# A change to a kernel

A Trainium2 kernel in raw Bass. Each change is traced through the code before it is run; then its result is given, and at the end why.

## The inputs

From the reference program:

~~~python
kernel_name = 'mk_sandwich_d1_jaxref_r4_f4a655'
~~~

The reference program's inputs, by name, type and shape:

~~~text
L0_attn_x: float32 [4, 1024, 256]
L0_attn_norm_w: float32 [256]
L0_attn_in_proj_w: float32 [256, 1024]
L0_attn_conv_w: float32 [512, 1, 4]
L0_attn_dt_w: float32 [512, 512]
L0_attn_dt_b: float32 [512]
L0_attn_A_log: float32 [512, 16]
L0_attn_B_w: float32 [512, 16]
L0_attn_C_w: float32 [512, 16]
L0_attn_D_skip: float32 [512]
L0_attn_out_proj_w: float32 [512, 256]
L0_ffn_gate_w: float32 [256, 8]
L0_ffn_Wg: float32 [8, 256, 704]
L0_ffn_Wu: float32 [8, 256, 704]
L0_ffn_Wd: float32 [8, 704, 256]
L0_ffn_Sg: float32 [256, 352]
L0_ffn_Su: float32 [256, 352]
L0_ffn_Sd: float32 [352, 256]
~~~

## The kernel

This version passes the check below. Parts that the changes do not touch are left out, as marked.

~~~python
from contextlib import ExitStack
import concourse.bass as bass
from concourse import mybir
F32 = mybir.dt.float32
I32 = mybir.dt.int32
U32 = mybir.dt.uint32
ALU = mybir.AluOpType
ACT = mybir.ActivationFunctionType
AX = mybir.AxisListType
P = 128
DM = 256
DI = 512
NS = 16
TAPS = 4
E = 8
TOPK = 2
FI = 704
SI = 352
NTOK = 4096
CH = 512
NCH = NTOK // CH
J = CH // P
KD = DM // P
ND = DI // P
SLOTS = NS * ND
CAP = NTOK + P
NT = NTOK * TOPK // P + E - 1
RW = DM + 8
TOK, P1, P2, I1 = DM, DM + 1, DM + 2, DM + 3
SPARE = E * CAP
EPS_LN = 1e-5
EPS_RMS = 1e-6
SIT = [(t * P, min(P, SI - t * P)) for t in range((SI + P - 1) // P)]
FIT = [(t * P, min(P, FI - t * P)) for t in range((FI + P - 1) // P)]
NSI = len(SIT)
FH = FI // 2
LOGEXP = "natural_log_exp_and_others"
LEAD = {"xnT0": 61, "xnT1": 62}
PROJ = {"gate0": 0, "gate1": 2, "gate2": 9, "gate3": 11, "inner0": 13, "inner1": 15, "inner2": 17, "inner3": 19,
        "cv0": 21, "cv1": 24, "cv2": 27, "cv3": 30, "bT": 33, "dt0": 36, "bc": 38, "dt1": 40, "dt2": 44, "dt3": 49}
POST = {"y0": 4, "y1": 6, "y2": 7, "y3": 8, "out0": 10, "out1": 16, "xfT0": 47, "xfT1": 48, "logit": 51, "sg0": 52, "sg1": 54, "sg2": 56,
        "su0": 57, "rank": 58, "su1": 59, "su2": 63, "sd0": SLOTS + 3, "sd1": SLOTS + 5}
POST_END = SLOTS + 12
NA, NH, NQ = 2, 2, 3
THIRD = (0, 1, 2, 2)
AHEAD_ACT, AHEAD_POOL, AHEAD_ROW = NA - 1, 3, 12
NR = NB = 4
def bank_table():
    turn = []
    for loop in range(-2, NCH + 2):
        for k in range(SLOTS):
            for names, c, slot in ((POST, loop - 2, SLOTS + k), (PROJ, loop + 1, k), (POST, loop - 1, k), (LEAD, loop + 2, k)):
                turn += [(name, c) for name, at in names.items() if at == slot and 0 <= c < NCH]
    return {use: (i % NQ, i // NQ + 1) for i, use in enumerate(turn)}
PLACE = bank_table()
def build(nc, x, norm_w, in_proj_w, conv_w, dt_w, dt_b, A_log, B_w, C_w, D_skip, out_proj_w,
# ... lines 57 to 59 left out
    x1_d = nc.dram_tensor("x1_scratch", (NTOK, DM), F32).ap()
    sh_d = nc.dram_tensor("sum_scratch", (NTOK + P, DM), F32).ap()
    xs_d = nc.dram_tensor("expert_in_scratch", (SPARE + E * P, RW), F32).ap()
    b_d = nc.dram_tensor("b_scratch", (NCH * NS, CH), F32).ap()
    with ExitStack() as top:
        def sem(name):
            return top.enter_context(nc.semaphore(name))
        def sbp(name, shape, dt=F32):
            return top.enter_context(nc.sbuf_tensor(name, shape, dt))
        ident = sbp("ident", [P, P])
# ... lines 70 to 77 left out
def newton(e, s_in, s_chain, s_out, c, m, v, r, t, nm):
    n = 4 * c
    e.wait_ge(s_in, c + 1)
    e.tensor_scalar(nm[:], m[:, :, 0], -1.0, None, ALU.mult)
    e.tensor_tensor(t[:], r[:], r[:], ALU.mult).then_inc(s_chain, 1)
    e.wait_ge(s_chain, n + 1)
    e.tensor_tensor(t[:], t[:], v[:], ALU.mult).then_inc(s_chain, 1)
    e.wait_ge(s_chain, n + 2)
    e.tensor_scalar(t[:], t[:], -0.5, 1.5, ALU.mult, ALU.add).then_inc(s_chain, 1)
    e.wait_ge(s_chain, n + 3)
    e.tensor_tensor(r[:], r[:], t[:], ALU.mult).then_inc(s_chain, 1)
    e.wait_ge(s_chain, n + 4)
    e.tensor_tensor(nm[:], nm[:], r[:], ALU.mult).then_inc(s_out, 1)
def phase1(nc, sem, x_rows, norm_w, in_proj_w, conv_w, dt_w, dt_b, A_log, B_w, C_w, D_skip,
           out_proj_w, gate_w, Sg, Su, Sd, b_d, x1_d, sh_d, xs_d, ident, base, padi, iota_e, te, tab):
    with ExitStack() as ctx:
        def sb(name, shape, dt=F32):
            return ctx.enter_context(nc.sbuf_tensor(name, shape, dt))
        def bank(name):
            return ctx.enter_context(nc.psum_tensor(name, [P, 512], F32))
# ... lines 98 to 108 left out
        dskip = sb("dskip", [P, ND])
# ... lines 110 to 128 left out
        xc = [sb(f"xc{i}", [P, ND, CH]) for i in range(2)]
# ... lines 130 to 137 left out
        hs = sb("hs", [P, 2, CH])
        yT = [sb(f"yT{i}", [P, J, DI]) for i in range(2)]
# ... lines 140 to 172 left out
        tif = sb("tif", [P, NT + 1])
        ge = sb("ge", [P, NT + 1, E])
        gn = sb("gn", [1, NT + 1, E])
        tr = sb("tr", [1, NT + 1])
        tp = sb("tp", [1, NT + 1])
        iop = sb("iop", [P, 1], I32)
        iopf = sb("iopf", [P, 1])
        padf = sb("padf", [P, E])
        zro = sb("zro", [P, RW])
        bA = [bank(f"bA{i}") for i in range(NA)]
        bH = [bank(f"bH{i}") for i in range(NH)]
        bY = bank("bY")
        A = [bank(f"A{i}") for i in range(NQ)]
        full = [sem(f"full{i}") for i in range(NQ)]
        free = [sem(f"free{i}") for i in range(NQ)]
        s_w = sem("s_w"); s_w2 = sem("s_w2"); s_c = sem("s_c"); s_id = sem("s_id"); s_cst = sem("s_cst"); s_an = sem("s_an")
        s_x = sem("s_x"); s_p0v = sem("s_p0v"); s_p0r = sem("s_p0r"); s_p0n = sem("s_p0n"); s_xn = sem("s_xn")
        s_ln = sem("s_ln"); s_sil = sem("s_sil"); s_ssil = sem("s_ssil"); s_dt = sem("s_dt"); s_u = sem("s_u")
        s_bb = sem("s_bb"); s_bs = sem("s_bs"); s_bl = [sem(f"s_bl{i}") for i in range(NR)]; s_a = sem("s_a"); s_scan = sem("s_scan")
        s_ht = sem("s_ht"); s_y = sem("s_y"); s_hl = sem("s_hl")
        s_xr = sem("s_xr"); s_o1 = sem("s_o1"); s_o2 = sem("s_o2"); s_o3 = sem("s_o3"); s_x1 = sem("s_x1")
        s_l1 = sem("s_l1"); s_l2 = sem("s_l2"); s_l3 = sem("s_l3"); s_xf = sem("s_xf"); s_x1s = sem("s_x1s")
        s_hd = sem("s_hd"); s_ex = sem("s_ex"); s_ln0 = sem("s_ln0"); s_ln1 = sem("s_ln1"); s_ln2 = sem("s_ln2")
        s_cx = sem("s_cx"); s_nx = sem("s_nx"); s_co = sem("s_co"); s_no = sem("s_no"); s_cl = sem("s_cl"); s_nl = sem("s_nl")
        s_cr = sem("s_cr"); s_cp = sem("s_cp"); s_te = sem("s_te"); s_on = sem("s_on"); s_rt = sem("s_rt"); s_hs = sem("s_hs"); s_ya = sem("s_ya"); s_y0 = sem("s_y0")
        s_m = sem("s_m"); s_e2 = sem("s_e2"); s_pos = sem("s_pos"); s_sc = sem("s_sc"); s_shs = sem("s_shs")
        s_pad = sem("s_pad"); s_padd = sem("s_padd"); s_z = sem("s_z"); s_tk = sem("s_tk")
        def at(name, c):
            return A[PLACE[name, c][0]]
        def fullsem(name, c):
            return full[PLACE[name, c][0]]
        def freesem(name, c):
            return free[PLACE[name, c][0]]
        def room(e, name, c):
            b, n = PLACE[name, c]
            if n > 1:
                e.wait_ge(free[b], n - 1)
        def filled(e, name, c):
            b, n = PLACE[name, c]
            e.wait_ge(full[b], n)
        def emptied(e, name, c):
            b, n = PLACE[name, c]
            e.wait_ge(free[b], n)
        def summed(e, m):
            if m % J:
                e.wait_ge(s_y, (J - 1) * (m // J) + m % J)
            else:
                e.wait_ge(s_hs, m // J + 1)
        def rows_of(d, c):
            return d[c * CH:(c + 1) * CH, :].rearrange("(j p) d -> p j d", p=P)
        def sp_lead(e, k, c):
            if k == 44:
                if c:
                    e.wait_ge(s_xn, J * c)
                e.dma_start(xp[:], rows_of(x_rows, c)).then_inc(s_x, 16)
        def sp_proj(e, k, c):
            if k == 37:
                emptied(e, "bT", c)
                e.dma_start(b_d[c * NS:(c + 1) * NS, :], bT[0:NS, :]).then_inc(s_bs, 16)
        def sp_post(e, k, c):
            if k == 1:
                e.dma_start(xr[:], rows_of(x_rows, c)).then_inc(s_xr, 16)
            if k == 35:
                e.wait_ge(s_x1, c + 1)
                e.dma_start(rows_of(x1_d, c), xr[:]).then_inc(s_x1s, 16)
            if k == SLOTS - 1:
                e.wait_ge(s_xf, J * (c + 1))
                e.wait_ge(s_x1s, 16 * (c + 1))
        def sp_row(e, c, n):
            if n == 0:
                e.wait_ge(s_bs, 16 * (c + 1))
            used = c * SLOTS + (n - NR) * ND + ND
            if used > 0:
                e.wait_ge(s_bb, used)
            e.dma_start(br[:, n % NR, :], b_d[c * NS + n:c * NS + n + 1, :].broadcast_to([P, CH])).then_inc(s_bl[n % NR], 16)
        def sp_main(e, c, k):
            if k % ND == 0:
                n = k // ND + AHEAD_ROW // ND
                if n < NS:
                    sp_row(e, c, n)
                elif c + 1 < NCH:
                    sp_row(e, c + 1, n - NS)
        def spare_rows(e):
            e.wait_ge(s_id, 3)
            e.dma_start(sh_d[NTOK:NTOK + P, :], zro[:, 0:DM]).then_inc(s_z, 16)
            for x_ in range(E):
                e.dma_start(xs_d[SPARE + x_ * P:SPARE + (x_ + 1) * P, :], zro[:]).then_inc(s_z, 16)
        def late_weights(e):
            e.dma_start(w_dt[:], dt_w.rearrange("(k p) n -> p k n", p=P)).then_inc(s_w2, 16)
            e.dma_start(w_out[:], out_proj_w.rearrange("(k p) n -> p k n", p=P)).then_inc(s_w2, 16)
            e.dma_start(w_gt[:], gate_w.rearrange("(k p) n -> p k n", p=P)).then_inc(s_w2, 16)
            e.dma_start(w_sg[:], Sg.rearrange("(k p) n -> p k n", p=P)).then_inc(s_w2, 16)
            e.dma_start(w_su[:], Su.rearrange("(k p) n -> p k n", p=P)).then_inc(s_w2, 16)
            for t, (i0, n) in enumerate(SIT):
                e.dma_start(w_sd[0:n, t, :], Sd[i0:i0 + n, :]).then_inc(s_w2, 16)
        def pe_lead(e, k, c):
            for h in range(KD):
                b = f"xnT{h}"
                if k == LEAD[b]:
                    e.wait_ge(s_xn, J * (c + 1))
                    room(e, b, c)
                    for j in range(J):
                        i = e.transpose(at(b, c)[:, j * P:(j + 1) * P], xn[:, j, h * P:(h + 1) * P], ident[:])
                    i.then_inc(fullsem(b, c), 1)
        def pe_proj(e, k, c):
            xcs = xc[c % 2]
            for d in range(ND):
                b = f"gate{d}"
                q = k - PROJ[b]
                if 0 <= q < KD:
                    if q == 0:
                        room(e, b, c)
                        if d == 0:
                            emptied(e, "xnT1", c)
                    i = e.matmul(at(b, c)[:], w_in[:, q, DI + d * P:DI + (d + 1) * P], xnT[:, q, :], start=(q == 0), stop=(q == KD - 1))
                    if q == KD - 1:
# ... lines 289 to 291 left out
                if 0 <= q < KD:
# ... lines 293 to 295 left out
                    if q == KD - 1:
                        i.then_inc(fullsem(b, c), 1)
                b = f"cv{d}"
                for q in range(TAPS):
                    if k == PROJ[b] + THIRD[q]:
                        if q == 0:
                            room(e, b, c)
                            e.wait_ge(s_hd, c + 1)
                            emptied(e, f"inner{d}", c)
                        i = e.matmul(at(b, c)[:], w_tap[:, d, q, :], xin[:, d, q:q + CH], start=(q == 0), stop=(q == TAPS - 1))
                        if q == TAPS - 1:
                            i.then_inc(fullsem(b, c), 1)
            for q in range(ND):
                if k == PROJ["bT"] + THIRD[q]:
                    if q == 0:
                        room(e, "bT", c)
                        emptied(e, "cv3", c)
                    i = e.matmul(at("bT", c)[0:2 * NS, :], w_bc[:, q, :], xcs[:, q, :], start=(q == 0), stop=(q == ND - 1))
                    if q == ND - 1:
                        i.then_inc(fullsem("bT", c), 1)
            for m in range(ND):
                b = f"dt{m}"
                q = k - PROJ[b]
                if 0 <= q < ND:
                    if q == 0:
                        room(e, b, c)
                        if m == 0:
                            emptied(e, "cv3", c)
                    i = e.matmul(at(b, c)[:], w_dt[:, q, m * P:(m + 1) * P], xcs[:, q, :], start=(q == 0), stop=(q == ND - 1))
                    if q == ND - 1:
                        i.then_inc(fullsem(b, c), 1)
            if k == PROJ["bc"]:
                room(e, "bc", c)
                emptied(e, "bT", c)
                for j in range(J):
                    i = e.transpose(at("bc", c)[:, j * 2 * NS:(j + 1) * 2 * NS], bT[:, j * P:(j + 1) * P], ident[0:2 * NS, 0:2 * NS])
                i.then_inc(fullsem("bc", c), 1)
        def pe_post(e, k, c):
            par = c % 2
            for d in range(ND):
                b = f"y{d}"
                if k == POST[b]:
                    e.wait_ge(s_y, (J - 1) * NS * (c + 1))
                    e.wait_ge(s_y0, c + 1)
                    room(e, b, c)
                    for j in range(J):
                        i = e.transpose(at(b, c)[:, j * P:(j + 1) * P], yT[par][:, j, d * P:(d + 1) * P], ident[:])
                    i.then_inc(fullsem(b, c), 1)
            for h in range(2):
                b = f"out{h}"
                for q in range(2 * ND):
                    if k == POST[b] + q // 2:
                        if q == 0:
                            room(e, b, c)
                            if h == 0:
                                emptied(e, "y3", c)
                        j, kk = 2 * h + q // ND, q % ND
                        i = e.matmul(at(b, c)[:, (j % 2) * DM:(j % 2 + 1) * DM], xc[par][:, kk, j * P:(j + 1) * P], w_out[:, kk, :],
                                     start=(kk == 0), stop=(kk == ND - 1))
                        if q == 2 * ND - 1:
                            i.then_inc(fullsem(b, c), 1)
            for h in range(KD):
                b = f"xfT{h}"
                if k == POST[b]:
                    e.wait_ge(s_xf, J * (c + 1))
                    room(e, b, c)
                    for j in range(J):
                        i = e.transpose(at(b, c)[:, j * P:(j + 1) * P], xf[:, j, h * P:(h + 1) * P], ident[:])
                    i.then_inc(fullsem(b, c), 1)
            if k == POST["logit"]:
                room(e, "logit", c)
                emptied(e, "xfT1", c)
                for j in range(J):
                    for h in range(KD):
                        i = e.matmul(at("logit", c)[:, j * E:(j + 1) * E], xfT[:, h, j * P:(j + 1) * P], w_gt[:, h, :], start=(h == 0), stop=(h == KD - 1))
                i.then_inc(fullsem("logit", c), 1)
            for t, (i0, n) in enumerate(SIT):
                b = f"sg{t}"
                q = k - POST[b]
                if 0 <= q < KD:
# ... lines 376 to 380 left out
            if k == POST["rank"]:
                e.wait_ge(s_m, c + 1)
                room(e, "rank", c)
                m = mm_[:].rearrange("p j e -> p (j e)")
                e.matmul(at("rank", c)[:, 0:(J + 1) * E], below[:], m, start=True, stop=False)
                for q in range(1, J + 1):
                    i = e.matmul(at("rank", c)[:, q * E:(J + 1) * E], ones[:], m[:, 0:(J + 1 - q) * E], start=False, stop=(q == J))
                i.then_inc(fullsem("rank", c), 1)
            for t, (i0, n) in enumerate(SIT):
# ... lines 390 to 397 left out
            for h in range(2):
                b = f"sd{h}"
                for q in range(2):
                    if k == POST[b] + q:
                        if q == 0:
                            room(e, b, c)
                            if h == 0:
                                emptied(e, "su2", c)
                        j = 2 * h + q
                        for t, (i0, n) in enumerate(SIT):
                            i = e.matmul(at(b, c)[:, q * DM:(q + 1) * DM], sgs[0:n, t, j * P:(j + 1) * P], w_sd[0:n, t, :],
                                         start=(t == 0), stop=(t == NSI - 1))
                        if q == 1:
                            i.then_inc(fullsem(b, c), 1)
        def pe_main(e, c, k):
            n, d = divmod(k, ND)
            g = c * SLOTS + k
            if g < ND:
                return
            if d == 0:
                e.wait_ge(s_scan, g)
            if g >= ND + NH:
                summed(e, g - ND - NH)
            for q in range(ND):
                i = e.transpose(bH[g % NH][:, q * P:(q + 1) * P], hh[:, (n - 1) % 2, q, d * P:(d + 1) * P], ident[:])
            i.then_inc(s_ht, 1)
        def pe_add(e, c, k):
            n, d = divmod(k, ND)
            q = c * NS + n - 1
            if d != 2 or q < 0:
                return
            e.wait_ge(s_hs, q + 1)
            if q % NS == 0 and q:
                e.wait_ge(s_y0, q // NS)
            e.matmul(bY[:], ident[:], hs[:, q % 2, :], start=(q % NS == 0), stop=(q % NS == NS - 1)).then_inc(s_ya, 1)
        def act_lead(e, k, c):
            if k == 52:
                e.wait_ge(s_p0v, c + 1)
                e.activation(r0[:], va[:], ACT.Ln).then_inc(s_ln0, 1)
                e.wait_ge(s_ln0, c + 1)
                e.activation(r0[:], r0[:], ACT.Exp, scale=-0.5).then_inc(s_p0r, 1)
            if k == 59:
                e.wait_ge(s_p0n, c + 1)
                if c:
                    filled(e, "xnT1", c - 1)
                for j in range(J):
                    e.activation(xn[:, j, :], xp[:, j, :], ACT.Identity, scale=r0[:, j:j + 1], bias=nmr[:, j:j + 1]).then_inc(s_xn, 1)
            for h in range(KD):
                if k == 62 + h:
                    filled(e, f"xnT{h}", c)
                    e.copy(xnT[:, h, :], at(f"xnT{h}", c)[:]).then_inc(freesem(f"xnT{h}", c), 1)
        def act_proj(e, k, c):
            par = c % 2
            for d in range(ND):
                if k == (2, 4, 11, 13)[d]:
                    filled(e, f"gate{d}", c)
                    if d == 0 and c:
                        emptied(e, f"inner{ND - 1}", c - 1)
                    e.copy(sg[:, d, :], at(f"gate{d}", c)[:]).then_inc(freesem(f"gate{d}", c), 1)
            if k == 13:
                emptied(e, "gate3", c)
                e.activation(sg[:].rearrange("p d t -> p (d t)"), sg[:].rearrange("p d t -> p (d t)"), ACT.Silu).then_inc(s_sil, 1)
                e.preload_act_table_set(LOGEXP)
            for d in range(ND):
                if k == (24, 27, 30, 33)[d]:
                    filled(e, f"cv{d}", c)
                    if c >= 2:
                        filled(e, "out1", c - 2)
                    e.copy(xc[par][:, d, :], at(f"cv{d}", c)[:]).then_inc(freesem(f"cv{d}", c), 1)
            if k == 36:
                filled(e, "bT", c)
                if c:
                    e.wait_ge(s_bs, 16 * c)
                e.copy(bT[:], at("bT", c)[0:2 * NS, :]).then_inc(freesem("bT", c), 1)
            if k == 39:
                filled(e, "bc", c)
                if c >= 2:
                    e.wait_ge(s_y, (J - 1) * NS * (c - 1))
                e.copy(bc[par][:].rearrange("p j s -> p (j s)"), at("bc", c)[:, 0:J * 2 * NS]).then_inc(freesem("bc", c), 1)
            for m in range(ND):
                if k == (40, 44, 48, 53)[m]:
                    if m == 0 and c >= 2:
                        e.wait_ge(s_bb, SLOTS * (c - 1))
                    filled(e, f"dt{m}", c)
                    e.activation(u[par][:, m, :], at(f"dt{m}", c)[:], ACT.Relu, bias=b_dt[:, m:m + 1])
                    e.activation(dt[par][:, m, :], at(f"dt{m}", c)[:], ACT.Abs, bias=b_dt[:, m:m + 1]).then_inc(freesem(f"dt{m}", c), 1)
                if k == (41, 45, 49, 54)[m]:
                    emptied(e, f"dt{m}", c)
                    e.activation(dt[par][:, m, :], dt[par][:, m, :], ACT.Exp, scale=-1.0).then_inc(s_ex, 1)
                if k == (42, 46, 50, 55)[m]:
                    e.wait_ge(s_ex, ND * c + m + 1)
                    e.activation(dt[par][:, m, :], dt[par][:, m, :], ACT.Ln, bias=1.0).then_inc(s_ln, 1)
        def act_post(e, k, c):
            for h in range(2):
                if k == (14, 20)[h]:
                    filled(e, f"out{h}", c)
                    if h == 0 and c:
                        e.wait_ge(s_shs, 16 * c)
                    e.copy(on[:, 2 * h:2 * h + 2, :].rearrange("p j d -> p (j d)"), at(f"out{h}", c)[:]).then_inc(freesem(f"out{h}", c), 1)
            if k == 25:
                e.wait_ge(s_o1, c + 1)
                e.activation(r2[:], va2[:], ACT.Ln).then_inc(s_ln1, 1)
                e.wait_ge(s_ln1, c + 1)
                e.activation(r2[:], r2[:], ACT.Exp, scale=-0.5).then_inc(s_o2, 1)
            if k == 32:
                e.wait_ge(s_o3, c + 1)
                for j in range(J):
                    i = e.activation(on[:, j, :], on[:, j, :], ACT.Identity, scale=r2[:, j:j + 1], bias=nmr2[:, j:j + 1])
                i.then_inc(s_on, 1)
            if k == 39:
                e.wait_ge(s_l1, c + 1)
                e.activation(r2[:], va2[:], ACT.Ln).then_inc(s_ln2, 1)
                e.wait_ge(s_ln2, c + 1)
                e.activation(r2[:], r2[:], ACT.Exp, scale=-0.5).then_inc(s_l2, 1)
            if k == 45:
                if c:
                    e.wait_ge(s_sc, 16 * J * TOPK * c)
                e.wait_ge(s_l3, c + 1)
                for j in range(J):
                    e.activation(xf[:, j, 0:DM], xr[:, j, :], ACT.Identity, scale=r2[:, j:j + 1], bias=nmr2[:, j:j + 1]).then_inc(s_xf, 1)
            for h in range(KD):
                if k == 48 + h:
                    filled(e, f"xfT{h}", c)
                    e.copy(xfT[:, h, :], at(f"xfT{h}", c)[:]).then_inc(freesem(f"xfT{h}", c), 1)
            if k == 58:
                e.wait_ge(s_m, c + 1)
                e.activation(e2[:], dif[:], ACT.Exp).then_inc(s_e2, 1)
            for t, (i0, n) in enumerate(SIT):
                if k == (54, 56, 58)[t]:
                    filled(e, f"sg{t}", c)
                    e.copy(sgs[0:n, t, :], at(f"sg{t}", c)[0:n, :]).then_inc(freesem(f"sg{t}", c), 1)
            if k == 58:
                emptied(e, "sg2", c)
                for t, (i0, n) in enumerate(SIT):
                    e.activation(sgs[0:n, t, :], sgs[0:n, t, :], ACT.Silu).then_inc(s_ssil, 1)
                e.preload_act_table_set(LOGEXP)
            for h in range(2):
                if k == SLOTS + (5, 7)[h]:
                    filled(e, f"sd{h}", c)
                    e.wait_ge(s_x1, c + 1)
                    e.copy(sh[:, 2 * h:2 * h + 2, :].rearrange("p j d -> p (j d)"), at(f"sd{h}", c)[:]).then_inc(freesem(f"sd{h}", c), 1)
            if k == SLOTS + 7:
                emptied(e, "sd0", c)
                emptied(e, "sd1", c)
                e.dma_start(rows_of(sh_d, c), sh[:]).then_inc(s_shs, 16)
        def act_decay(e, c, k):
            n, d = divmod(k, ND)
            g = c * SLOTS + k
            if n == 0:
                e.wait_ge(s_dt, ND * c + d + 1)
            if g >= NA:
                e.wait_ge(s_scan, g - NA + 1)
            e.activation(bA[g % NA][:], dt[c % 2][:, d, :], ACT.Exp, scale=a_neg[:, d, n:n + 1]).then_inc(s_a, 1)
        def act_main(e, c, k):
            if k + AHEAD_ACT < SLOTS:
                act_decay(e, c, k + AHEAD_ACT)
            elif c + 1 < NCH:
                act_decay(e, c + 1, k + AHEAD_ACT - SLOTS)
        def act_sum(e, c, k):
            n, d = divmod(k, ND)
            q = c * NS + n - 1
            if d or q < 0:
                return
            e.wait_ge(s_ht, J * q + 1)
            if q >= 2:
                e.wait_ge(s_ya, q - 1)
            if n == 1:
                emptied(e, "bc", c)
            cs = q // NS
            e.activation(hs[:, q % 2, :], bH[(c * SLOTS + k) % NH][:], ACT.Identity, scale=bc[cs % 2][:, 0, NS + q % NS:NS + q % NS + 1]).then_inc(s_hs, 1)
        def act_summed(e, c, k):
            if k == 3 and c:
                e.wait_ge(s_ya, NS * c)
                e.copy(yT[(c - 1) % 2][:, 0, :], bY[:]).then_inc(s_y0, 1)
        def dve_lead(e, k, c):
            if k == 48:
                e.wait_ge(s_x, 16 * (c + 1))
                for j in range(J):
                    i = e.bn_stats(st[:, j, :], xp[:, j, :])
                i.then_inc(s_cx, 1)
            if k == 49:
                e.wait_ge(s_cx, 2 * c + 1)
                if c:
                    e.wait_ge(s_p0n, c)
                for j in range(J):
                    i = e.bn_aggr(mv[:, j, :], st[:, j, :])
                i.then_inc(s_cx, 1)
        def dve_proj(e, k, c):
            for d in range(ND):
                if k == (16, 18, 20, 22)[d]:
                    e.wait_ge(s_hd, c + 1)
                    e.wait_ge(s_sil, c + 1)
                    filled(e, f"inner{d}", c)
                    e.tensor_tensor(xin[:, d, TAPS - 1:], sg[:, d, :], at(f"inner{d}", c)[:], ALU.mult).then_inc(freesem(f"inner{d}", c), 1)
        def dve_post(e, k, c):
            par = c % 2
            for d in range(ND):
                if k == POST[f"y{d}"] + 1:
                    filled(e, f"y{d}", c)
                    e.scalar_tensor_tensor(out=xc[par][:, d, :], in0=xc[par][:, d, :], scalar=dskip[:, d:d + 1], in1=at(f"y{d}", c)[:],
                                           op0=ALU.mult, op1=ALU.add).then_inc(freesem(f"y{d}", c), 1)
            for h in range(2):
                if k == (16, 22)[h]:
                    emptied(e, f"out{h}", c)
                    for j in (2 * h, 2 * h + 1):
                        i = e.bn_stats(st2[:, j, :], on[:, j, :])
                    i.then_inc(s_co, 1)
            if k == 23:
                e.wait_ge(s_co, 3 * c + 2)
                if c:
                    e.wait_ge(s_l3, c)
                for j in range(J):
                    i = e.bn_aggr(mv2[:, j, :], st2[:, j, :])
                i.then_inc(s_co, 1)
            if k == 35:
                e.wait_ge(s_x1, c + 1)
                for j in range(J):
                    i = e.bn_stats(st2[:, j, :], xr[:, j, :])
                i.then_inc(s_cl, 1)
            if k == 36:
                e.wait_ge(s_cl, 2 * c + 1)
                for j in range(J):
                    i = e.bn_aggr(mv2[:, j, :], st2[:, j, :])
                i.then_inc(s_cl, 1)
# ... lines 622 to 624 left out
            if k == 53:
                emptied(e, "logit", c)
                if c:
                    e.wait_ge(s_m, c)
                for j in range(J):
                    i = e.max(mx[:, j, :], lg[:, j, :])
                i.then_inc(s_cr, 1)
            if k == 54:
                e.wait_ge(s_cr, 4 * c + 1)
                for j in range(J):
                    i = e.max_index(ix[:, j, :], mx[:, j, :], lg[:, j, :])
                i.then_inc(s_cr, 1)
            if k == 56:
                e.wait_ge(s_cr, 4 * c + 3)
                for kk in range(TOPK):
                    i = e.tensor_tensor(oh[:, kk, :, :], iota_e[:].unsqueeze(1).broadcast_to([P, J, E]),
                                        ixf[:, :, kk:kk + 1].broadcast_to([P, J, E]), ALU.is_equal)
                i.then_inc(s_cr, 1)
            if k == 59:
                filled(e, "rank", c)
                e.tensor_tensor(pos8[:], at("rank", c)[:, 0:J * E].rearrange("p (j e) -> p j e", e=E),
                                base[:].unsqueeze(1).broadcast_to([P, J, E]), ALU.add).then_inc(s_cp, 1)
            if k == 60:
                e.wait_ge(s_cp, 3 * c + 1)
                e.tensor_tensor(base[:], base[:], at("rank", c)[:, J * E:(J + 1) * E], ALU.add).then_inc(freesem("rank", c), 1)
            if k == 62:
                e.wait_ge(s_cp, 3 * c + 2)
                if c:
                    e.wait_ge(s_rt, c)
                e.reciprocal(xf[:, :, P1], e2p[:])
                for kk in range(TOPK):
                    i = e.tensor_reduce(posf[:, :, kk], prd[:, kk, :, :], AX.X, ALU.add)
                i.then_inc(s_cp, 1)
            for t, (i0, n) in enumerate(SIT):
                if k == (60, 61, SLOTS + 1)[t]:
                    e.wait_ge(s_ssil, NSI * c + t + 1)
                    filled(e, f"su{t}", c)
                    e.tensor_tensor(sgs[0:n, t, :], sgs[0:n, t, :], at(f"su{t}", c)[0:n, :], ALU.mult).then_inc(freesem(f"su{t}", c), 1)
        def dve_scan(e, c, k):
            n, d = divmod(k, ND)
# ... lines 665 to 674 left out
            e.tensor_tensor_scan(hh[:, n % 2, d, :], bA[g % NA][:], bb[:, k % NB, :], hl[:, n, d:d + 1] if c % 2 else 0.0,
                                 ALU.mult, ALU.add).then_inc(s_scan, 1)
        def dve_sum(e, c, k):
            n, d = divmod(k, ND)
# ... lines 679 to 684 left out
            if n == 1:
                if d == 1:
                    emptied(e, "bc", c)
                e.tensor_scalar(yy[:, d, :], bH[g % NH][:], cm, None, ALU.mult).then_inc(s_y, 1)
            else:
                summed(e, g - 2 * ND)
                e.scalar_tensor_tensor(out=yy[:, d, :], in0=bH[g % NH][:], scalar=cm, in1=yy[:, d, :],
                                       op0=ALU.mult, op1=ALU.add).then_inc(s_y, 1)
        def table_ends(e):
            emptied(e, "rank", NCH - 1)
            e.tensor_copy(iopf[:], iop[:])
            e.tensor_scalar(capf[:], iota_e[:], float(CAP), None, ALU.mult)
            e.tensor_copy(tif[:], tii[:]).then_inc(s_te, 1)
            e.wait_ge(s_te, 1)
            e.tensor_scalar(padf[:], base[:], iopf[:, 0:1], None, ALU.add)
            e.tensor_tensor(cnt[:], base[:], capf[:], ALU.subtract).then_inc(s_te, 1)
            e.wait_ge(s_te, 2)
            e.tensor_copy(padi[:], padf[:]).then_inc(s_pad, 1)
            e.tensor_scalar(cnti[:], cnt[:], float(P - 1), None, ALU.add).then_inc(s_te, 1)
            e.wait_ge(s_te, 3)
            e.tensor_single_scalar(nti[:], cnti[:], P.bit_length() - 1, ALU.arith_shift_right).then_inc(s_te, 1)
            e.wait_ge(s_te, 4)
            e.tensor_copy(ntf[:], nti[:]).then_inc(s_te, 1)
            e.wait_ge(s_te, 5)
            e.tensor_tensor_scan(cum[:], one8[:], ntf[:], 0.0, ALU.mult, ALU.add).then_inc(s_te, 1)
        def table_tiles(e):
            each = [P, NT + 1, E]
            e.wait_ge(s_te, 6)
            e.tensor_tensor(ge[:], tif[:].unsqueeze(2).broadcast_to(each), cum[:].unsqueeze(1).broadcast_to(each), ALU.is_ge).then_inc(s_te, 1)
            each = [1, NT + 1, E]
            e.wait_ge(s_te, 7)
            e.tensor_reduce(te[:], ge[:], AX.X, ALU.add)
            e.tensor_tensor(gn[:], ge[0:1], ntf[0:1].unsqueeze(1).broadcast_to(each), ALU.mult).then_inc(s_te, 1)
            e.wait_ge(s_te, 8)
            e.tensor_scalar(tab[:, 0, :], te[0:1], float(E - 1), None, ALU.min)
            e.tensor_scalar(tr[:], te[0:1], float(CAP), None, ALU.mult)
            e.tensor_reduce(tp[:], gn[:], AX.X, ALU.add).then_inc(s_te, 1)
            e.wait_ge(s_te, 9)
            e.tensor_tensor(tp[:], tif[0:1], tp[:], ALU.subtract).then_inc(s_te, 1)
            e.wait_ge(s_te, 10)
            e.scalar_tensor_tensor(out=tab[:, 1, :], in0=tp[:], scalar=float(P), in1=tr[:], op0=ALU.mult, op1=ALU.add)
        def pool_lead(e, k, c):
            if k == 50:
                e.wait_ge(s_cx, 2 * c + 2)
                if c:
                    e.wait_ge(s_xn, J * c)
                e.tensor_scalar(va[:], mv[:, :, 1], 1.0 + EPS_RMS, EPS_LN * EPS_RMS, ALU.mult, ALU.add).then_inc(s_p0v, 1)
            if k == 54:
                newton(e, s_p0r, s_nx, s_p0n, c, mv, va, r0, tn, nmr)
        def pool_proj(e, k, c):
            par = c % 2
            if k == 5:
                if c:
                    filled(e, "cv3", c - 1)
                if c % 2:
                    e.tensor_copy(xin[:, :, 0:TAPS - 1], xin[:, :, CH:CH + TAPS - 1]).then_inc(s_hd, 1)
                else:
                    e.memset(xin[:, :, 0:TAPS - 1], 0.0).then_inc(s_hd, 1)
            for m in range(ND):
                if k == (43, 47, 51, 56)[m]:
                    e.wait_ge(s_ln, ND * c + m + 1)
                    e.tensor_tensor(dt[par][:, m, :], dt[par][:, m, :], u[par][:, m, :], ALU.add).then_inc(s_dt, 1)
                if k == (44, 48, 52, 57)[m]:
                    e.wait_ge(s_dt, ND * c + m + 1)
                    emptied(e, f"cv{m}", c)
                    e.tensor_tensor(u[par][:, m, :], dt[par][:, m, :], xc[par][:, m, :], ALU.mult).then_inc(s_u, 1)
        def pool_post(e, k, c):
            if k == 24:
                e.wait_ge(s_co, 3 * c + 3)
                if c:
                    e.wait_ge(s_xf, J * c)
                e.tensor_scalar(va2[:], mv2[:, :, 1], 1.0, EPS_LN, ALU.mult, ALU.add).then_inc(s_o1, 1)
            if k == 28:
                newton(e, s_o2, s_no, s_o3, c, mv2, va2, r2, tn2, nmr2)
            if k == 37:
                e.wait_ge(s_cl, 2 * c + 2)
                e.tensor_scalar(va2[:], mv2[:, :, 1], 1.0, EPS_LN, ALU.mult, ALU.add).then_inc(s_l1, 1)
            if k == 41:
                newton(e, s_l2, s_nl, s_l3, c, mv2, va2, r2, tn2, nmr2)
            if k == 55:
                e.wait_ge(s_cr, 4 * c + 2)
                e.tensor_tensor(dif[:], mx[:, :, 1], mx[:, :, 0], ALU.subtract)
                e.tensor_copy(ixf[:], ix[:, :, 0:TOPK]).then_inc(s_cr, 1)
            if k == 50:
                e.wait_ge(s_xf, J * (c + 1))
                e.iota(xf[:].bitcast(I32)[:, :, TOK], [[P, J]], base=c * CH, channel_multiplier=1).then_inc(s_tk, 1)
            if k == 57:
                e.wait_ge(s_cr, 4 * c + 4)
                e.tensor_tensor(mm_[:, 0:J, :], oh[:, 0, :, :], oh[:, 1, :, :], ALU.add).then_inc(s_m, 1)
            if k == 61:
                e.wait_ge(s_e2, c + 1)
                e.tensor_scalar(e2p[:], e2[:], 1.0, None, ALU.add)
                e.wait_ge(s_cp, 3 * c + 1)
                for kk in range(TOPK):
                    i = e.tensor_tensor(prd[:, kk, :, :], oh[:, kk, :, :], pos8[:], ALU.mult)
                i.then_inc(s_cp, 1)
            if k == SLOTS:
                e.wait_ge(s_cp, 3 * c + 3)
                if c:
                    e.wait_ge(s_sc, 16 * J * TOPK * c)
                e.tensor_copy(posl[:], posf[:]).then_inc(s_pos, 1)
                e.tensor_tensor(xf[:, :, P2], e2[:], xf[:, :, P1], ALU.mult)
                e.tensor_copy(xf[:, :, I1], ixf[:, :, 0]).then_inc(s_rt, 1)
            if k == 33:
                e.wait_ge(s_on, c + 1)
                e.wait_ge(s_xr, 16 * (c + 1))
                e.tensor_tensor(xr[:].rearrange("p j d -> p (j d)"), xr[:].rearrange("p j d -> p (j d)"),
                                on[:].rearrange("p j d -> p (j d)"), ALU.add).then_inc(s_x1, 1)
            for j in range(J):
                if k == SLOTS + 2 + 2 * j:
                    e.wait_ge(s_pos, c + 1)
                    e.wait_ge(s_xf, J * (c + 1))
                    e.wait_ge(s_rt, c + 1)
                    e.wait_ge(s_tk, c + 1)
                    for kk in range(TOPK):
                        e.indirect_dma_start(out=xs_d, out_offset=bass.IndirectOffsetOnAxis(ap=posl[:, j, kk:kk + 1], axis=0),
                                             in_=xf[:, j, :], in_offset=None).then_inc(s_sc, 16)
        def pool_input(e, c, k):
            n, d = divmod(k, ND)
            g = c * SLOTS + k
            if n == 0:
                e.wait_ge(s_u, ND * c + d + 1)
            if d == 0:
                e.wait_ge(s_bl[n % NR], 16 * (NS // NR * c + n // NR + 1))
            if g >= NB:
                e.wait_ge(s_scan, g - NB + 1)
            e.tensor_tensor(bb[:, k % NB, :], u[c % 2][:, d, :], br[:, n % NR, :], ALU.mult).then_inc(s_bb, 1)
        def pool_main(e, c, k):
            if k + AHEAD_POOL < SLOTS:
                pool_input(e, c, k + AHEAD_POOL)
            elif c + 1 < NCH:
                pool_input(e, c + 1, k + AHEAD_POOL - SLOTS)
            if c % 2 == 0 and k % ND == ND - 1 and k > ND:
                pool_last(e, c, k // ND - 1)
        def pool_last(e, c, n):
            e.wait_ge(s_scan, c * SLOTS + n * ND + ND)
            e.tensor_copy(hl[:, n, :], hh[:, n % 2, :, CH - 1]).then_inc(s_hl, 1)
        block = ctx.enter_context(nc.Block())
        @block.sync
        def _(e):
            e.dma_start(w_in[:], in_proj_w.rearrange("(k p) n -> p k n", p=P)).then_inc(s_w, 16)
            e.dma_start(w_nm[:], norm_w.rearrange("(k p) -> p k", p=P), allow_slow_non_contiguous=True).then_inc(s_w, 16)
            e.dma_start(w_cv[:], conv_w.rearrange("(k p) a t -> p k (a t)", p=P)).then_inc(s_w, 16)
            e.dma_start(w_bc[:, :, 0:NS], B_w.rearrange("(k p) n -> p k n", p=P)).then_inc(s_w, 16)
            e.dma_start(w_bc[:, :, NS:2 * NS], C_w.rearrange("(k p) n -> p k n", p=P)).then_inc(s_w, 16)
            e.dma_start(b_dt[:], dt_b.rearrange("(k p) -> p k", p=P), allow_slow_non_contiguous=True).then_inc(s_w, 16)
            e.dma_start(a_log[:], A_log.rearrange("(k p) n -> p k n", p=P)).then_inc(s_w, 16)
            e.dma_start(dskip[:], D_skip.rearrange("(k p) -> p k", p=P), allow_slow_non_contiguous=True).then_inc(s_w, 16)
            for loop in range(-2, NCH + 2):
                if loop == -1:
# ... lines 835 to 853 left out
        def _(e):
            e.memset(ident[:], 0.0).then_inc(s_c, 1)
            e.memset(below[:], 1.0).then_inc(s_c, 1)
            e.memset(ones[:], 1.0).then_inc(s_c, 1)
# ... lines 858 to 866 left out
            e.iota(zro[:].bitcast(I32)[:, TOK:TOK + 1], [[0, 1]], base=NTOK, channel_multiplier=1).then_inc(s_id, 1)
            e.affine_select(out=ident[:], in_=ident[:], compare_op=ALU.not_equal, fill=1.0, base=0, pattern=[[-1, P]], channel_multiplier=1).then_inc(s_id, 1)
            e.affine_select(out=below[:], in_=below[:], compare_op=ALU.is_gt, fill=0.0, base=0, pattern=[[1, P]], channel_multiplier=-1).then_inc(s_id, 1)
            e.wait_ge(s_id, 3)
# ... lines 871 to 972 left out
def phase2(nc, sem, Wg, Wu, Wd, x1_d, sh_d, xs_d, out_rows, ident, te, tab):
    with ExitStack() as ctx:
        def sb(name, shape, dt=F32):
            return ctx.enter_context(nc.sbuf_tensor(name, shape, dt))
        def bank(name):
            return ctx.enter_context(nc.psum_tensor(name, [P, 512], F32))
        NF = len(FIT)
        NB4 = 4
        NX = 4
        UT = 4
        NU = NTOK // P // UT
# ... lines 984 to 1011 left out
        def pe_expert(e, t):
            return e.value_load(tab[0:1, 0, t:t + 1], min_val=0, max_val=E - 1)
        def pe_inner(e, ex, t, w, banks, s_):
            for f in range(2):
                for k in range(KD):
                    i = e.matmul(banks[f][:, 0:FH], xtT[:, t % 2, k, :], w[:, bass.ds(ex * (KD * FI) + (k * FI + f * FH), FH)],
                                 start=(k == 0), stop=(k == KD - 1))
            i.then_inc(s_, 1)
        def pe_gate(e, t, ex):
            e.wait_ge(s_wt, ex * 64 + 64)
            e.nop(nofuse=True)
            e.wait_ge(s_kx, t + 1)
            if t:
                e.wait_ge(s_si, t)
            pe_inner(e, ex, t, w_g, bG, s_g)
        def pe_up(e, t, ex):
            if t:
                e.wait_ge(s_h, t)
            pe_inner(e, ex, t, w_u, bU, s_gu)
        def pe_turn_h(e, t):
            e.wait_ge(s_h, t + 1)
            if t:
                e.wait_ge(s_ka, t)
                e.wait_ge(s_kb, t)
            for q, (i0, n) in enumerate(FIT):
                b, o = (bHA, q) if q < NB4 else (bHB, q - NB4)
                i = e.transpose(b[0:n, o * P:(o + 1) * P], hm[:, t % 2, i0:i0 + n], ident[:])
            i.then_inc(s_th, 1)
        def pe_turn_in(e, t):
            e.wait_ge(s_in[t % NX], 16 * (t // NX + 1))
            if t:
                e.wait_ge(s_kx, t)
            for k in range(KD):
                i = e.transpose(bX[:, k * P:(k + 1) * P], xt[:, t % NX, k * P:(k + 1) * P], ident[:])
            i.then_inc(s_tx, 1)
        def pe_down(e, t, ex):
            e.wait_ge(s_ka, t + 1)
            e.wait_ge(s_kb, t + 1)
            if t:
                e.wait_ge(s_yt, t)
            else:
                e.wait_ge(s_zr, 2)
            for q in range(NF):
                i = e.matmul(bD[:, 0:DM], hT[:, t % 2, q, :], w_d[:, bass.ds(ex * (NF * DM) + q * DM, DM)],
                             start=(q == 0), stop=(q == NF - 1))
            i.then_inc(s_dn, 1)
        def dve_gate(e, t):
            x_ = xt[:, t % NX, :]
            g = gt[:, t % 2:t % 2 + 1]
            e.wait_ge(s_in[t % NX], 16 * (t // NX + 1))
            if t >= 2:
                e.wait_ge(s_yt, t - 1)
            e.tensor_scalar(g, x_[:, I1:I1 + 1], te[:, t:t + 1], x_[:, P1:P1 + 1], ALU.is_equal, ALU.mult).then_inc(s_gm, 1)
            e.wait_ge(s_gm, t + 1)
            e.tensor_tensor(g, g, x_[:, P2:P2 + 1], ALU.max).then_inc(s_gt, 1)
        def unit_rows(d, u):
            return d[u * UT * P:(u + 1) * UT * P, :].rearrange("(j p) d -> p j d", p=P)
        def dve_stats(e, u):
            e.wait_ge(s_acc[u], 16)
            if u:
                e.wait_ge(s_st, 2 * u)
            for q in range(UT):
                i = e.bn_stats(st[:, q, :], acc[:, u, q, :])
            i.then_inc(s_st, 1)
            e.wait_ge(s_st, 2 * u + 1)
            for q in range(UT):
                i = e.bn_aggr(mv[:, u, q, :], st[:, q, :])
            i.then_inc(s_st, 1)
        def dve_out(e, u):
            e.wait_ge(s_x1u, 16 * NU)
            for q in range(UT):
                if q % 2 == 0:
                    e.wait_ge(s_no3, UT * u + q + 2)
                    e.tensor_tensor(x1s[:, u, q:q + 2, :].rearrange("p j d -> p (j d)"), x1s[:, u, q:q + 2, :].rearrange("p j d -> p (j d)"),
                                    acc[:, u, q:q + 2, :].rearrange("p j d -> p (j d)"), ALU.add).then_inc(s_o, 1)
        def pool_stats(e, u):
            e.wait_ge(s_st, 2 * u + 2)
            e.tensor_scalar(va[:, u, :], mv[:, u, :, 1], 1.0, EPS_LN, ALU.mult, ALU.add).then_inc(s_va, 1)
            newton(e, s_rr, s_nn, s_nm, u, mv[:, u], va[:, u], rr[:, u], tn, nm[:, u])
        def act_root(e, u):
            e.wait_ge(s_va, u + 1)
            e.activation(rr[:, u, :], va[:, u, :], ACT.Ln).then_inc(s_rl, 1)
            e.wait_ge(s_rl, u + 1)
            e.activation(rr[:, u, :], rr[:, u, :], ACT.Exp, scale=-0.5).then_inc(s_rr, 1)
        def act_norm(e, u):
            e.wait_ge(s_nm, u + 1)
            for q in range(UT):
                e.activation(acc[:, u, q, :], acc[:, u, q, :], ACT.Identity, scale=rr[:, u, q:q + 1], bias=nm[:, u, q:q + 1]).then_inc(s_no3, 1)
# ... lines 1100 to 1163 left out
        def _(e):
            for t in range(-1, NT + 1):
# ... lines 1166 to 1172 left out
                if t >= 1:
                    e.wait_ge(s_th, t)
                    if t >= 3:
                        e.wait_ge(s_dn, t - 2)
                    e.copy(hT[:, (t - 1) % 2, 0:NB4, :].rearrange("p k q -> p (k q)"), bHA[:]).then_inc(s_ka, 1)
                if t + 1 < NT:
                    e.wait_ge(s_tx, t + 2)
                    if t + 1 >= 2:
                        e.wait_ge(s_gu, t)
                    e.copy(xtT[:, (t + 1) % 2, :, :].rearrange("p k q -> p (k q)"), bX[:, 0:KD * P]).then_inc(s_kx, 1)
            e.preload_act_table_set(LOGEXP)
            for u in range(NU + 1):
# ... lines 1185 to 1189 left out
        def _(e):
# ... lines 1191 to 1193 left out
            for t in range(NT + 1):
# ... lines 1195 to 1212 left out
                if t:
# ... lines 1214 to 1216 left out
                    e.wait_ge(s_gt, t)
                    e.tensor_scalar(yt[:, (t - 1) % 2, :], bD[:, 0:DM], gt[:, (t - 1) % 2:(t - 1) % 2 + 1], None, ALU.mult).then_inc(s_yt, 1)
            for u in range(NU + 2):
                if u < NU:
# ... lines 1221 to 1223 left out
_INS = ["L0_attn_x", "L0_attn_norm_w", "L0_attn_in_proj_w", "L0_attn_conv_w", "L0_attn_dt_w", "L0_attn_dt_b",
        "L0_attn_A_log", "L0_attn_B_w", "L0_attn_C_w", "L0_attn_D_skip", "L0_attn_out_proj_w",
        "L0_ffn_gate_w", "L0_ffn_Wg", "L0_ffn_Wu", "L0_ffn_Wd", "L0_ffn_Sg", "L0_ffn_Su", "L0_ffn_Sd"]
def kernel(**inputs):
# ... lines 1228 to 1233 left out
    for name in _INS:
        a = _np.ascontiguousarray(inputs[name])
        arrays[f"in_{name}_dram"] = a
        args.append(nc.dram_tensor(f"in_{name}_dram", a.shape, _mybir.dt.from_np(a.dtype), kind="ExternalInput").ap())
    args.append(nc.dram_tensor("out_0_dram", inputs["L0_attn_x"].shape, _mybir.dt.float32, kind="ExternalOutput").ap())
# ... lines 1239 to 1242 left out
~~~

## The check

Each version is built for the chip and then run in the instruction-level simulator with its race detector on. The run must end, and the outputs must be finite and agree with the reference within bounds. A version can fail by a data race, a semaphore race, a deadlock, NaN or inf, wrong values, a read of memory that it has not written, or a refusal by the build. The simulator fills memory that was never written with NaN and refuses most reads of bytes that still belong to an earlier tile.

## Change 1, to the kernel above

~~~diff
--- before.py
+++ after.py
@@ -194,9 +194,10 @@
         s_l1 = sem("s_l1"); s_l2 = sem("s_l2"); s_l3 = sem("s_l3"); s_xf = sem("s_xf"); s_x1s = sem("s_x1s")
         s_hd = sem("s_hd"); s_ex = sem("s_ex"); s_ln0 = sem("s_ln0"); s_ln1 = sem("s_ln1"); s_ln2 = sem("s_ln2")
         s_cx = sem("s_cx"); s_nx = sem("s_nx"); s_co = sem("s_co"); s_no = sem("s_no"); s_cl = sem("s_cl"); s_nl = sem("s_nl")
-        s_cr = sem("s_cr"); s_cp = sem("s_cp"); s_te = sem("s_te"); s_on = sem("s_on"); s_rt = sem("s_rt"); s_hs = sem("s_hs"); s_ya = sem("s_ya"); s_y0 = sem("s_y0")
+        s_cr = sem("s_cr"); s_cp = sem("s_cp"); s_te = sem("s_te"); s_on = sem("s_on"); s_rt = sem("s_rt"); s_hs = sem("s_hs"); s_ya = sem("s_ya"); s_y0 = sem("s_y0"); s_ds = sem("s_ds")
         s_m = sem("s_m"); s_e2 = sem("s_e2"); s_pos = sem("s_pos"); s_sc = sem("s_sc"); s_shs = sem("s_shs")
         s_pad = sem("s_pad"); s_padd = sem("s_padd"); s_z = sem("s_z"); s_tk = sem("s_tk")
+        xds = yT[0][:, 0, :]
         def at(name, c):
             return A[PLACE[name, c][0]]
         def fullsem(name, c):
@@ -336,9 +337,8 @@
                 b = f"y{d}"
                 if k == POST[b]:
                     e.wait_ge(s_y, (J - 1) * NS * (c + 1))
-                    e.wait_ge(s_y0, c + 1)
                     room(e, b, c)
-                    for j in range(J):
+                    for j in range(1, J):
                         i = e.transpose(at(b, c)[:, j * P:(j + 1) * P], yT[par][:, j, d * P:(d + 1) * P], ident[:])
                     i.then_inc(fullsem(b, c), 1)
             for h in range(2):
@@ -348,6 +348,7 @@
                         if q == 0:
                             room(e, b, c)
                             if h == 0:
+                                e.wait_ge(s_y0, c + 1)
                                 emptied(e, "y3", c)
                         j, kk = 2 * h + q // ND, q % ND
                         i = e.matmul(at(b, c)[:, (j % 2) * DM:(j % 2 + 1) * DM], xc[par][:, kk, j * P:(j + 1) * P], w_out[:, kk, :],
@@ -429,7 +430,13 @@
             e.wait_ge(s_hs, q + 1)
             if q % NS == 0 and q:
                 e.wait_ge(s_y0, q // NS)
-            e.matmul(bY[:], ident[:], hs[:, q % 2, :], start=(q % NS == 0), stop=(q % NS == NS - 1)).then_inc(s_ya, 1)
+            if q % NS == 0:
+                e.wait_ge(s_ds, c + 1)
+                e.matmul(bY[:], ident[:], xds, start=True, stop=False)
+            for h in range(ND):
+                i = e.matmul(bY[:, h * P:(h + 1) * P], hs[:, q % 2, h * P:(h + 1) * P], ident[:], start=False, stop=(q % NS == NS - 1 and h == ND - 1),
+                             is_transpose=True)
+            i.then_inc(s_ya, 1)
         def act_lead(e, k, c):
             if k == 52:
                 e.wait_ge(s_p0v, c + 1)
@@ -509,7 +516,7 @@
                 e.activation(r2[:], va2[:], ACT.Ln).then_inc(s_ln2, 1)
                 e.wait_ge(s_ln2, c + 1)
                 e.activation(r2[:], r2[:], ACT.Exp, scale=-0.5).then_inc(s_l2, 1)
-            if k == 45:
+            if k == 37:
                 if c:
                     e.wait_ge(s_sc, 16 * J * TOPK * c)
                 e.wait_ge(s_l3, c + 1)
@@ -568,7 +575,7 @@
         def act_summed(e, c, k):
             if k == 3 and c:
                 e.wait_ge(s_ya, NS * c)
-                e.copy(yT[(c - 1) % 2][:, 0, :], bY[:]).then_inc(s_y0, 1)
+                e.copy(xc[(c - 1) % 2][:, :, 0:P], bY[:].rearrange("p (d t) -> p d t", d=ND)).then_inc(s_y0, 1)
         def dve_lead(e, k, c):
             if k == 48:
                 e.wait_ge(s_x, 16 * (c + 1))
@@ -594,7 +601,7 @@
             for d in range(ND):
                 if k == POST[f"y{d}"] + 1:
                     filled(e, f"y{d}", c)
-                    e.scalar_tensor_tensor(out=xc[par][:, d, :], in0=xc[par][:, d, :], scalar=dskip[:, d:d + 1], in1=at(f"y{d}", c)[:],
+                    e.scalar_tensor_tensor(out=xc[par][:, d, P:], in0=xc[par][:, d, P:], scalar=dskip[:, d:d + 1], in1=at(f"y{d}", c)[:, P:],
                                            op0=ALU.mult, op1=ALU.add).then_inc(freesem(f"y{d}", c), 1)
             for h in range(2):
                 if k == (16, 22)[h]:
@@ -748,6 +755,11 @@
                     e.wait_ge(s_dt, ND * c + m + 1)
                     emptied(e, f"cv{m}", c)
                     e.tensor_tensor(u[par][:, m, :], dt[par][:, m, :], xc[par][:, m, :], ALU.mult).then_inc(s_u, 1)
+            if k == 37:
+                emptied(e, f"cv{ND - 1}", c)
+                if c:
+                    e.wait_ge(s_ya, NS * (c - 1) + 1)
+                e.tensor_tensor(xds.rearrange("p (d t) -> p d t", d=ND), xc[par][:, :, 0:P], dskip[:].unsqueeze(2).broadcast_to([P, ND, P]), ALU.mult).then_inc(s_ds, 1)
         def pool_post(e, k, c):
             if k == 24:
                 e.wait_ge(s_co, 3 * c + 3)
~~~

### Trace

1. The hunks in order.
 - Semaphores: adds `s_ds`, and `xds = yT[0][:, 0, :]`, a [P, 512] fp32 view of the j=0 row of `yT[0]`.
 - `pe_post` y{d}: drops the wait on `s_y0`; the transposes run over j = 1..3.
 - `pe_post` out0: gains `wait_ge(s_y0, c + 1)`.
 - `pe_add`: an identity matmul of `xds` opens each bY group; four `is_transpose=True` matmuls of `hs` blocks follow with start=False; one `s_ya` increment per q.
 - `act_post`: the block that writes `xf[:, j, 0:DM]` moves from k == 45 to k == 37.
 - `act_summed`: bY now goes to `xc[(c - 1) % 2][:, :, 0:P]`.
 - `dve_post` y{d}: works on columns P: only.
 - `pool_proj` k == 37: writes `xds` from `xc` and `dskip`, and increments `s_ds`.

2. `xds` bytes: who else touches them? The old writer was `e.copy(yT[(c - 1) % 2][:, 0, :], bY[:])`, now gone. The old reader was the j = 0 transpose, now outside `range(1, J)`. The `s_y` totals of (J-1) per state fit DVE writing j = 1..3 only; the definition of `yy` is left out of `dve_sum`. The new writer is Pool and the new reader is the PE identity matmul. For c = 0 the PE waits `s_ds >= 1`. For reuse at c = 1, Pool waits `s_ya >= 1`, reached by the add at q = 0, whose increment follows the identity matmul. For c = 7 it waits `s_ya >= 97`, and q = 96 is the first add of chunk 6. The Trainium skill states that matmuls complete in program order, so the increment covers the identity matmul too. The buffer is protected in both directions.

3. bY arithmetic. `hs` holds time on partitions and channels on the free axis. `hs[:, q % 2, h*P:(h+1)*P]` as the stationary operand against `ident` gives channels on partitions and time on columns. So bY column h*P+t holds channel h*P+p at time t. `xds` is laid out (d t), the same order, and holds D*x. The sum matches what `dve_post` formed before for j = 0.

4. Does the accumulation survive the transposes? The identity matmul has start=True over all 512 columns, clearing the bank's bits and setting them for each column. The later writes have start=False. The Trainium skill, on PSUM, says that transposes of 1- or 2-byte elements never accumulate; these are fp32, and it reports that an fp32 transpose sets the bits. It does not state outright that fp32 transposes add on trn2, so this stays a small uncertainty about values.

5. bY reuse. For c = 1, q = 16, the PE waits `s_hs >= 17`, `s_y0 >= 1`, then `s_ds >= 2`, before the identity matmul. `s_y0` comes from the ACT copy out of bY, so the old sum is read before it is cleared. `s_ya` still rises once per q: 16 at the end of chunk 0, 128 at the end. ACT's wait `s_ya >= q - 1` before refilling `hs[:, q % 2, :]` still covers all four transposes of q-2, since the increment is on the last.

6. `xc[par][:, :, 0:P]`: does the ACT copy race with an earlier reader? Pool's u product feeds `s_u`, then bb, `s_bb`, the scan, `s_scan`, the transposes, `s_ht` and the add, so it precedes `s_ya`. The `xds` read precedes `s_ds`, hence `s_ya`. The DVE write is columns 128..511, disjoint. The out0 matmul waits `s_y0 >= c + 1`. The next owner of the buffer, the cv copy of chunk c+2, waits `filled(e, "out1", c)`. Those orders are present.

7. Operands of the new Pool instruction: `xds`, `xc` and `dskip` are all SBUF, each fp32 with 128 partitions, and both sides have shape [P, 4, 128]. GpSimd touches no PSUM here. `dskip` is loaded by SP at the start; Pool's wait for that load falls in omitted lines, so nothing is concluded from it.

8. The move of the `xf` block. At k == 37 ACT now executes `e.wait_ge(s_l3, c + 1)`. Who raises `s_l3`? The only printed producer is Pool at k == 41: `newton(e, s_l2, s_nl, s_l3, c, mv2, va2, r2, tn2, nmr2)`, whose last line is `.then_inc(s_out, 1)` with `s_out` = `s_l3`. It increments once per chunk.

9. What does that newton wait for? Its first line is `e.wait_ge(s_in, c + 1)` with `s_in` = `s_l2`. `s_l2` is raised in `act_post` under `if k == 39`, by `e.activation(r2[:], r2[:], ACT.Exp, scale=-0.5).then_inc(s_l2, 1)`. Both ACT blocks sit in one function with the same chunk c. Could the slot order put 39 before 37? The slots are absolute positions in a loop counted upward, as `for k in range(SLOTS)` in `bank_table` shows, so 37 is emitted before 39.

10. First trip, c = 0. ACT reaches k = 37 with `s_l3` = 0 and waits for 1; the `if c:` wait does not apply. Pool can do k = 37 (`s_l1` becomes 1) and then stops at k = 41 at the latest, waiting for `s_l2 >= 1`. The instructions that raise `s_l2` stand behind ACT's blocked wait. The engine has one instruction stream and the wait holds it, so neither value ever rises. Earlier chunks cannot supply a surplus, as c = 0 is first. In the old order ACT ran k = 39, Pool k = 41, ACT k = 45, and the chain closed.

11. Remaining place: could a fault of another kind be met before this? Up to chunk 0's post work at k = 37, the new paths run the `xds` write of chunks 0 and 1 and the bY sums of chunk 0. Steps 2, 5 and 6 give those their orders, and the out0 wait on `s_y0` is met by ACT's k = 3 copy, ahead of 37. The fp32 transpose-add question is open, and it would show in values that are compared after the end of the run.

12. Weighing. The ring ACT k=37 (`s_l3`) → Pool k=41 (`s_l2`) → ACT k=39 is certain on every schedule and is met in the first chunk. The transpose accumulation is only possible and would show later. The forecast is that the run stops with ACT and Pool waiting on each other.

Verdict before the run: it deadlocks (chance of passing: 2 in 100).

### Result

The version deadlocked.

~~~text
DeadlockException: Deadlock detected!
simulate(): machine quiescent with 12 timeline(s) still parked — deadlock:
  Core 0: PL waits for DVE, DVE waits for ACT, ACT waits for PL.
  Core 0: PL is stuck at I-823 (TensorTensor, kernel.py:823): s_scan (Sem129) is 103 and must be >= 104. DVE I-10860 (TensorScalarPtr, kernel.py:682) would add 1, but comes 1 instruction after I-10859, where DVE is stuck; 408 more instructions would add to it.
  Core 0: DVE is stuck at I-10859 (EventSemaphore, just before kernel.py:682): s_a (Sem128) is 103 and must be >= 104. ACT I-3259 (Activation, kernel.py:557) would add 1, but comes 4 instructions after I-3254, where ACT is stuck; 408 more instructions would add to it.
  Core 0: ACT is stuck at I-3254 (Activation, kernel.py:524): s_l3 (Sem140) is 0 and must be >= 1. PL I-837 (TensorTensor, kernel.py:90) would add 1, but come
~~~

## Trying a fix

Steps 8 to 10 found this fault: I-3254 is ACT's first xf activation, held with s_l3 at 0 of 1. The cut message leaves Pool's I-837 in the newton behind I-823; DVE's s_a and Pool's s_scan, both 103 of 104, stall behind ACT. Slot 45 again follows Pool's slot 41.

~~~diff
--- before.py
+++ after.py
@@ -517,5 +517,5 @@
                 e.wait_ge(s_ln2, c + 1)
                 e.activation(r2[:], r2[:], ACT.Exp, scale=-0.5).then_inc(s_l2, 1)
-            if k == 37:
+            if k == 45:
                 if c:
                     e.wait_ge(s_sc, 16 * J * TOPK * c)
~~~

ACT now raises s_l2 at slot 39, Pool answers with s_l3 at 41, and ACT uses it at 45, still before the xfT0 transposes at 47. The D-skip seed and the transposed sums in bY stay. The waits around xds, bY and xc hold when recounted. The main risk is a wrong value, hidden so far, if the fp32 transposes with start=False do not add to the seed. That risk is moderate. Chance of passing: 83 in 100.

The patched version passed the check.

The run confirms the cure: ACT's wait for `s_l3` is met and the outputs agree with the reference, so the fp32 transposes with `start=False` satisfy the simulator; the patched version was not run on a chip. The patch adds no wait. It gives up one part of the change, the earlier slot for the `xf` block, and keeps the `xds` seed, the transposed sums and the `s_ds` order. The printed code shows no other place to mend.

## Why change 1 failed

The deciding rule is in the code: a wait must not stand ahead, on its own instruction stream, of an increment that it depends on through one or more other engines. Before the change the slots kept that order: ACT raised `s_l2` at 39, Pool's `newton` raised `s_l3` at 41, and ACT waited at 45. A chip would hang too, since the streams and semaphore counts are the same; not run there.

The trace in hindsight. The verdict was right. Steps 8 to 10 decided it. The dependency they name is real, but the reported ring runs through `s_scan` and `s_a`: Pool's wait is `g - NB + 1` = 104, so g = 107, which is chunk 1, slot 43, and `AHEAD_POOL` places it at main slot 40, before `newton` at 41.

Step 11 falls short with "the `xds` write of chunks 0 and 1 and the bY sums of chunk 0". Main chunk 1 was running, and `PROJ` uses loop + 1, so Pool had likely passed slot 37 with chunk 2's projection too, and chunk 1's sums had begun. The engine loops that fix this are left out.

Step 9 takes the slot order from `bank_table` for the same reason. Steps 2 and 7 leave `yy` and the `dskip` wait to omitted lines.

The patched version keeps the fp32 transposes doubted in step 4, so they satisfy the simulator.

To carry over. When a block is moved to an earlier slot of a hand-ordered pipeline, follow each of its waits through every other engine on the way back to its own queue, and check that the increment feeding the chain is still issued before the wait.
